# Rebalanced schedule of the DLRM tower: tail chunks, tile transposes, weight splits and product PSUM banks

A Trainium2 kernel in raw Bass, reviewed for correctness before it was run.

## The reference

~~~python
import numpy as np
import jax
import jax.numpy as jnp
def _softmax(x, axis=-1):
    return jax.nn.softmax(x, axis=axis)
def _gelu(x):
    return jax.nn.gelu(x, approximate=True)
def _silu(x):
    return jax.nn.silu(x)
def _sigmoid(x):
    return jax.nn.sigmoid(x)
def _layernorm(x, axis=-1, eps=1e-05):
    m = jnp.mean(x, axis=axis, keepdims=True)
    v = jnp.var(x, axis=axis, keepdims=True)
    return (x - m) / jnp.sqrt(v + eps)
def _scatter_add(tgt, idx, src, axis=0):
    return tgt.at[idx].add(src)
def _segment_sum(src, seg, n):
    return jax.ops.segment_sum(src, seg, n)
kernel_name = 'mk_dlrm_tower_d1_rec_r8_b48892'
def setup_inputs(seed: int=0):
    np.random.seed(seed)
    _w = jnp.asarray
    def _rec_inputs():
        import jax
        import jax.numpy as jnp
        _tk = jax.random.key(seed)
        ids = jnp.stack([jax.random.randint(jax.random.fold_in(_tk, 200 + f), (2048,), 0, v, jnp.int32) for f, v in enumerate([1000, 1000, 12500, 1250, 12500, 1250, 125000, 1000, 1000, 1250, 1000, 1250, 1000, 1000, 1000, 1250, 1000, 1000, 12500, 12500, 1000, 12500, 1000, 12500, 1250, 12500])], axis=1)
        tbl_0 = 0.05 * jax.random.normal(jax.random.fold_in(_tk, 500 + 0), (1000, 128), jnp.float32)
        tbl_1 = 0.05 * jax.random.normal(jax.random.fold_in(_tk, 500 + 1), (1000, 128), jnp.float32)
        tbl_2 = 0.05 * jax.random.normal(jax.random.fold_in(_tk, 500 + 2), (12500, 128), jnp.float32)
        tbl_3 = 0.05 * jax.random.normal(jax.random.fold_in(_tk, 500 + 3), (1250, 128), jnp.float32)
        tbl_4 = 0.05 * jax.random.normal(jax.random.fold_in(_tk, 500 + 4), (12500, 128), jnp.float32)
        tbl_5 = 0.05 * jax.random.normal(jax.random.fold_in(_tk, 500 + 5), (1250, 128), jnp.float32)
        tbl_6 = 0.05 * jax.random.normal(jax.random.fold_in(_tk, 500 + 6), (125000, 128), jnp.float32)
        tbl_7 = 0.05 * jax.random.normal(jax.random.fold_in(_tk, 500 + 7), (1000, 128), jnp.float32)
        tbl_8 = 0.05 * jax.random.normal(jax.random.fold_in(_tk, 500 + 8), (1000, 128), jnp.float32)
        tbl_9 = 0.05 * jax.random.normal(jax.random.fold_in(_tk, 500 + 9), (1250, 128), jnp.float32)
        tbl_10 = 0.05 * jax.random.normal(jax.random.fold_in(_tk, 500 + 10), (1000, 128), jnp.float32)
        tbl_11 = 0.05 * jax.random.normal(jax.random.fold_in(_tk, 500 + 11), (1250, 128), jnp.float32)
        tbl_12 = 0.05 * jax.random.normal(jax.random.fold_in(_tk, 500 + 12), (1000, 128), jnp.float32)
        tbl_13 = 0.05 * jax.random.normal(jax.random.fold_in(_tk, 500 + 13), (1000, 128), jnp.float32)
        tbl_14 = 0.05 * jax.random.normal(jax.random.fold_in(_tk, 500 + 14), (1000, 128), jnp.float32)
        tbl_15 = 0.05 * jax.random.normal(jax.random.fold_in(_tk, 500 + 15), (1250, 128), jnp.float32)
        tbl_16 = 0.05 * jax.random.normal(jax.random.fold_in(_tk, 500 + 16), (1000, 128), jnp.float32)
        tbl_17 = 0.05 * jax.random.normal(jax.random.fold_in(_tk, 500 + 17), (1000, 128), jnp.float32)
        tbl_18 = 0.05 * jax.random.normal(jax.random.fold_in(_tk, 500 + 18), (12500, 128), jnp.float32)
        tbl_19 = 0.05 * jax.random.normal(jax.random.fold_in(_tk, 500 + 19), (12500, 128), jnp.float32)
        tbl_20 = 0.05 * jax.random.normal(jax.random.fold_in(_tk, 500 + 20), (1000, 128), jnp.float32)
        tbl_21 = 0.05 * jax.random.normal(jax.random.fold_in(_tk, 500 + 21), (12500, 128), jnp.float32)
        tbl_22 = 0.05 * jax.random.normal(jax.random.fold_in(_tk, 500 + 22), (1000, 128), jnp.float32)
        tbl_23 = 0.05 * jax.random.normal(jax.random.fold_in(_tk, 500 + 23), (12500, 128), jnp.float32)
        tbl_24 = 0.05 * jax.random.normal(jax.random.fold_in(_tk, 500 + 24), (1250, 128), jnp.float32)
        tbl_25 = 0.05 * jax.random.normal(jax.random.fold_in(_tk, 500 + 25), (12500, 128), jnp.float32)
        _rk = jax.random.fold_in(_tk, 7)
        r_dense_features = -0.000292821 + 1.00034 * jax.random.normal(jax.random.fold_in(_rk, 101), (2048, 128), jnp.float32)
        W_top1 = 0.0405887 * jax.random.normal(jax.random.fold_in(_tk, 801), (607, 512), jnp.float32)
        W_top2 = 0.0441942 * jax.random.normal(jax.random.fold_in(_tk, 802), (512, 256), jnp.float32)
        W_top3 = 0.0625 * jax.random.normal(jax.random.fold_in(_tk, 803), (256, 1), jnp.float32)
        b_top1 = jnp.zeros((512,), jnp.float32)
        b_top2 = jnp.zeros((256,), jnp.float32)
        return (r_dense_features, ids, tbl_0, tbl_1, tbl_2, tbl_3, tbl_4, tbl_5, tbl_6, tbl_7, tbl_8, tbl_9, tbl_10, tbl_11, tbl_12, tbl_13, tbl_14, tbl_15, tbl_16, tbl_17, tbl_18, tbl_19, tbl_20, tbl_21, tbl_22, tbl_23, tbl_24, tbl_25, W_top1, b_top1, W_top2, b_top2, W_top3)
    r_dense_features, ids, tbl_0, tbl_1, tbl_2, tbl_3, tbl_4, tbl_5, tbl_6, tbl_7, tbl_8, tbl_9, tbl_10, tbl_11, tbl_12, tbl_13, tbl_14, tbl_15, tbl_16, tbl_17, tbl_18, tbl_19, tbl_20, tbl_21, tbl_22, tbl_23, tbl_24, tbl_25, W_top1, b_top1, W_top2, b_top2, W_top3 = _rec_inputs()
    def _L0_rec_setup():
        import jax, jax.numpy as jnp
        import numpy as np
        F = 26
        _TRIU_I, _TRIU_J = np.triu_indices(F + 1, k=1)
        key = jax.random.key(seed)
        k1, k2 = jax.random.split(key)
        B, D = (4096, 128)
        dense_features = jax.random.normal(k1, (B, D), dtype=jnp.float32)
        sparse_features = jax.random.normal(k2, (B, F, D), dtype=jnp.float32)
        return {'dense_features': dense_features, 'sparse_features': sparse_features}
    _L0_rec_all = _L0_rec_setup()
    _L0_rec_in = {k: v for k, v in _L0_rec_all.items() if k in ()}
    del _L0_rec_all
    return {'r_dense_features': r_dense_features, 'ids': ids, 'tbl_0': tbl_0, 'tbl_1': tbl_1, 'tbl_2': tbl_2, 'tbl_3': tbl_3, 'tbl_4': tbl_4, 'tbl_5': tbl_5, 'tbl_6': tbl_6, 'tbl_7': tbl_7, 'tbl_8': tbl_8, 'tbl_9': tbl_9, 'tbl_10': tbl_10, 'tbl_11': tbl_11, 'tbl_12': tbl_12, 'tbl_13': tbl_13, 'tbl_14': tbl_14, 'tbl_15': tbl_15, 'tbl_16': tbl_16, 'tbl_17': tbl_17, 'tbl_18': tbl_18, 'tbl_19': tbl_19, 'tbl_20': tbl_20, 'tbl_21': tbl_21, 'tbl_22': tbl_22, 'tbl_23': tbl_23, 'tbl_24': tbl_24, 'tbl_25': tbl_25, 'W_top1': W_top1, 'b_top1': b_top1, 'W_top2': W_top2, 'b_top2': b_top2, 'W_top3': W_top3}
def reference(r_dense_features, ids, tbl_0, tbl_1, tbl_2, tbl_3, tbl_4, tbl_5, tbl_6, tbl_7, tbl_8, tbl_9, tbl_10, tbl_11, tbl_12, tbl_13, tbl_14, tbl_15, tbl_16, tbl_17, tbl_18, tbl_19, tbl_20, tbl_21, tbl_22, tbl_23, tbl_24, tbl_25, W_top1, b_top1, W_top2, b_top2, W_top3):
    import jax
    import jax.numpy as jnp
    def _L0_rec_ref(dense_features, sparse_features):
        import jax, jax.numpy as jnp
        import numpy as np
        F = 26
        _TRIU_I, _TRIU_J = np.triu_indices(F + 1, k=1)
        combined = jnp.concatenate([dense_features[:, None, :], sparse_features], axis=1)
        interactions = jnp.einsum('bfd,bgd->bfg', combined, combined)
        interactions_flat = interactions[:, _TRIU_I, _TRIU_J]
        return jnp.concatenate([dense_features, interactions_flat], axis=1)
    e = jnp.stack([tbl_0[ids[:, 0]], tbl_1[ids[:, 1]], tbl_2[ids[:, 2]], tbl_3[ids[:, 3]], tbl_4[ids[:, 4]], tbl_5[ids[:, 5]], tbl_6[ids[:, 6]], tbl_7[ids[:, 7]], tbl_8[ids[:, 8]], tbl_9[ids[:, 9]], tbl_10[ids[:, 10]], tbl_11[ids[:, 11]], tbl_12[ids[:, 12]], tbl_13[ids[:, 13]], tbl_14[ids[:, 14]], tbl_15[ids[:, 15]], tbl_16[ids[:, 16]], tbl_17[ids[:, 17]], tbl_18[ids[:, 18]], tbl_19[ids[:, 19]], tbl_20[ids[:, 20]], tbl_21[ids[:, 21]], tbl_22[ids[:, 22]], tbl_23[ids[:, 23]], tbl_24[ids[:, 24]], tbl_25[ids[:, 25]]], axis=1)
    z = _L0_rec_ref(r_dense_features, e)
    z = z.reshape(z.shape[0], -1)
    h = jnp.concatenate([z, r_dense_features], axis=1)
    h = jnp.maximum(h @ W_top1 + b_top1, 0.0)
    h = jnp.maximum(h @ W_top2 + b_top2, 0.0)
    y = h @ W_top3
    return y
_drawn_inputs = setup_inputs
def setup_inputs(seed=0):
    import zlib
    import numpy as np
    out = dict(_drawn_inputs(seed))
    spreads = {'b_top1': (0.0, 0.1), 'b_top2': (0.0, 0.1)}
    factors = {}
    for name, (base, spread) in spreads.items():
        noise = np.random.default_rng([zlib.crc32(name.encode()), seed]).standard_normal(out[name].shape)
        drawn = base * np.exp(spread * noise) if base else spread * noise
        out[name] = jnp.asarray(drawn.astype(out[name].dtype))
    for name, factor in factors.items():
        out[name] = (out[name] * factor).astype(out[name].dtype)
    return out
~~~

## The kernel before

This version passed the check below.

~~~python
from contextlib import ExitStack
import concourse.bass as bass
from concourse import mybir
F32 = mybir.dt.float32
F16 = mybir.dt.float16
F32R = mybir.dt.float32r
I32 = mybir.dt.int32
ALU = mybir.AluOpType
ACT = mybir.ActivationFunctionType
P = 128
BATCH, D = 2048, 128
VOCAB = [1000, 1000, 12500, 1250, 12500, 1250, 125000, 1000, 1000, 1250, 1000, 1250, 1000,
         1000, 1000, 1250, 1000, 1000, 12500, 12500, 1000, 12500, 1000, 12500, 1250, 12500]
H1, H2 = 512, 256
SLOTS = len(VOCAB) + 1
COLS = SLOTS - 1
PAIRS = SLOTS * COLS // 2
PAIR_START = [c * COLS - c * (c - 1) // 2 for c in range(COLS)]
PICKED = [12, 13, 14, 16, 17, 22]
NX = len(PICKED)
ROWS = 1000
VP, VQ = 125, ROWS // 125
assert all(VOCAB[f] == ROWS for f in PICKED)
HI, LO = 0, 1
BATCHES = [(0, 1, 4), (4, 1, 4), (8, 1, 4), (12, 4, 2), (19, 1, 4), (24, 1, 3)]
NB = len(BATCHES)
HB = NB // 2
assert NB % 2 == 0
ARRIVING = [s + k * step for s, step, count in BATCHES for k in range(count)]
PLACE = [sum(x[2] for x in BATCHES[:b]) for b in range(NB)]
NG = len(ARRIVING) - 1
assert sorted(ARRIVING + [f + 1 for f in PICKED]) == list(range(SLOTS))
TILES = BATCH // P
TP = 2
PHASES = TILES // TP
NS = TP * P
RING = 4
ROUNDS = TILES // RING
assert RING == 2 * TP
GT = P // 4
GROUPS = TP * GT
PITCH = 32
KZ = PAIRS // 3
M1, M2 = H1 // P, H2 // P
PIECES = NX + 4
U_Z, U_ZT, U_H1, U_H2 = 0, 4, 6, 8
USES = 9
V, S = 0, 1
EMPTIER = [S, V, S, V, V, V, S, S, S]
CHUNKS = [range(0, 4), range(0), range(4, 6), range(6, 7), range(7, 8), range(8, 9)]
assert len(CHUNKS) == NX
FIRST_TILE = [range(0), range(0), range(0, 1), range(1, 3), range(3, 5), range(5, 6)]
SECOND_TILE = [range(0, 1), range(1, 3), range(3, 4), range(4, 5), range(5, 6)]
SECOND_AT_START = [range(0)] * 4 + [range(NB)]
assert len(FIRST_TILE) == NX
def even(batches):
    return [b for b in batches if b % 2 == 0]
def odd(batches):
    return [b for b in batches if b % 2 == 1]
def emptied(engine, uses):
    return sum(e == engine for e in EMPTIER[:uses])
def dlrm_tower(nc, dense, ids, tables, w1_in, b1_in, w2_in, b2_in, w3_in, out):
    with ExitStack() as ctx:
        def sb(name, shape, dt):
            return ctx.enter_context(nc.sbuf_tensor(name, shape, dt))
        def psum(name, shape):
            return ctx.enter_context(nc.psum_tensor(name, shape, F32))
        def sem(name):
            return ctx.enter_context(nc.semaphore(name))
        ident = sb("ident", [P, P], F32)
        ident16 = sb("ident16", [P, P], F16)
        vocab_i = sb("vocab_i", [P, VQ], I32)
        vocab_f = sb("vocab_f", [P, VQ], F32)
        ids_all = sb("ids_all", [P, TILES, len(VOCAB)], I32)
        ids16 = sb("ids16", [P, NX, TILES], F16)
        ids_phase = sb("ids_phase", [P, NX, TP], F16)
        ids_tile = sb("ids_tile", [P, RING, len(VOCAB)], I32)
        arrived = sb("arrived", [P, RING, NG + 1, D], F32)
        cols = sb("cols", [P, TP, P, PITCH], F32)
        pairs = sb("pairs", [GROUPS, 4, PAIRS], F32)
        ids_wide = sb("ids_wide", [P, 2, NS], F16)
        onehot = sb("onehot", [P, 2, VQ, NS], F32R)
        table = sb("table", [P, NX, 2, VQ * D], F32R)
        h1_full = sb("h1_full", [P, M1, NS], F32)
        h2 = sb("h2", [P, M2, NS], F32)
        w1 = sb("w1", [P, 2, 4, M1, P], F32R)
        w2 = sb("w2", [P, 2, M1, M2, P], F32R)
        with nc.sbuf_tensor("prod", [P, COLS, GROUPS], F32) as prod:
            pass
        h1 = sb("h1", [P, 2, M1, NS], F32R)
        with nc.sbuf_tensor("raw", [P, 2, VQ * D], F32) as raw:
            pass
        pairs_t = sb("pairs_t", [P, 2, 3, NS], F32R)
        dense_t = sb("dense_t", [P, 2, NS], F32R)
        w3 = sb("w3", [P, M2], F32)
        b1 = sb("b1", [P, M1], F32)
        b2 = sb("b2", [P, M2], F32)
        y_all = sb("y_all", [P, TILES], F32)
        ps_ids = psum("ps_ids", [P, NS])
        ps_pick_y = psum("ps_pick_y", [P, 2, NS])
        ps_pick, ps_y = ps_pick_y[:, 0, :], ps_pick_y[:, 1, 0:TP]
        ps_tr = psum("ps_tr", [P, 2, 4 * P])
        ps_prod = psum("ps_prod", [P, 4, 4, P])
        s_raw = [sem("s_raw0"), sem("s_raw1")]
        s_sum = sem("s_sum")
        s_hi = sem("s_hi")
        s_lo = sem("s_lo")
        s_ids = sem("s_ids")
        s_ids16 = sem("s_ids16")
        s_ident = sem("s_ident")
        s_ident0 = sem("s_ident0")
        s_const = sem("s_const")
        s_small = sem("s_small")
        s_zero = sem("s_zero")
        s_phase = sem("s_phase")
        s_idt = [sem(f"s_idt{k}") for k in range(RING)]
        s_dense = [sem(f"s_dense{k}") for k in range(RING)]
        s_rows = [sem(f"s_rows{k}") for k in range(RING)]
        s_wide_ps = sem("s_wide_ps")
        s_wide = sem("s_wide")
        s_onehot = sem("s_onehot")
        s_pick = sem("s_pick")
        s_picked = sem("s_picked")
        s_tr = sem("s_tr")
        s_cols = [sem("s_cols_v"), sem("s_cols_s")]
        s_prod_ps = sem("s_prod_ps")
        s_prod = [sem("s_prod_v"), sem("s_prod_s")]
        s_dense_hi = sem("s_dense_hi")
        s_dense_lo = sem("s_dense_lo")
        s_pairs_hi = sem("s_pairs_hi")
        s_h1_hi = sem("s_h1_hi")
        s_h1_lo = sem("s_h1_lo")
        s_tail_ps = sem("s_tail_ps")
        s_tail = [sem("s_tail_v"), sem("s_tail_s")]
        s_y_ps = sem("s_y_ps")
        s_y = sem("s_y")
        s_turn = sem("s_turn")
        s_turn_pe = sem("s_turn_pe")
        s_out = sem("s_out")
        ids_rows = ids.rearrange("(p t) f -> p t f", t=TILES)
        dense_rows = dense.rearrange("(p t) d -> p t d", t=TILES)
        def batch_columns(t, b):
            s0, step, count = BATCHES[b]
            return cols[:, t, :, s0:s0 + (count - 1) * step + 1:step].rearrange("d p s -> d s p")
        def empty_batch(engine, copy, me, n, t, b):
            count = BATCHES[b][2]
            engine.wait_ge(s_tr, (n * TP + t) * NB + b + 1)
            copy(batch_columns(t, b), ps_tr[:, b % 2, 0:count * P].rearrange("d (s p) -> d s p", s=count)
                 ).then_inc(s_cols[me], 1)
        def empty_products(copy, t, h, done):
            b = 2 * (h % 2)
            g = t * GT + 8 * h
            for j in range(4):
                at = slice(32 * j, 32 * j + 32)
                for_j = ps_prod[at, b:b + 2, :, j * COLS:(j + 1) * COLS].rearrange("r b g c -> r (b g) c")
                last = copy(prod[at, :, g:g + 8].rearrange("r c g -> r g c"), for_j)
            last.then_inc(done, 1)
        def empty_pairs(copy, u, done):
            for c in range(8 * u, min(8 * u + 8, COLS)):
                half = slice(GROUPS * (c % 2), GROUPS * (c % 2) + GROUPS)
                bank = ps_prod[half, u % 4, (c % 8) // 2].rearrange("g (j r) -> g j r", j=4)
                start, n = PAIR_START[c], COLS - c
                last = copy(pairs[:, :, start:start + n], bank[:, :, c + 1:SLOTS])
            last.then_inc(done, 1)
        def pair_rows(u):
            thirds = range(2) if u == U_ZT else range(2, 3)
            bank = ps_prod[0:KZ, u % 4].rearrange("k a b -> k (a b)")[:, 0:len(thirds) * NS]
            return thirds, bank.rearrange("k (z j g) -> k z j g", z=len(thirds), j=4)
        def pair_part(part, thirds):
            dst = pairs_t[0:KZ, part, thirds[0]:thirds[-1] + 1, :]
            return dst.rearrange("k z (g j) -> k z j g", j=4)
        def piece(i):
            buf = raw[:, i % 2, :]
            if i < NX:
                return buf[0:VP], table[0:VP, i, HI, :], table[0:VP, i, LO, :]
            if i < NX + 3:
                k0, count, rows = [(0, 1, P), (1, 2, KZ), (3, 1, KZ)][i - NX]
                src = buf[0:rows, 0:count * H1].rearrange("p (k j m) -> p k m j", k=count, m=M1)
                return src, w1[0:rows, HI, k0:k0 + count], w1[0:rows, LO, k0:k0 + count]
            src = buf.rearrange("p (k j m) -> p k m j", k=M1, m=M2)
            return src, w2[:, HI], w2[:, LO]
        block = ctx.enter_context(nc.Block())
        @block.sync
        def _(sp):
            sp.dma_start(ids_all[:], ids_rows).then_inc(s_ids, 16)
            def load_tile(r, k, first):
                if not first:
                    sp.wait_ge(s_rows[k], 16 * NG * r)
                sp.dma_start(ids_tile[:, k, :], ids_rows[:, bass.ds(r * RING + k, 1), :].rearrange("p a f -> p (a f)")
                             ).then_inc(s_idt[k], 16)
                if not first:
                    sp.wait_ge(s_tr, (r - 1) * RING * NB + (k + 1) * NB)
                sp.dma_start(arrived[:, k, 0, :], dense_rows[:, bass.ds(r * RING + k, 1), :].rearrange("p a d -> p (a d)")
                             ).then_inc(s_dense[k], 16)
            def load_piece(i):
                if i >= 2:
                    sp.wait_ge(s_lo, i - 1)
                buf = raw[:, i % 2, :]
                if i < NX:
                    sp.dma_start(buf[0:VP], tables[PICKED[i]].rearrange("(p q) d -> p (q d)", q=VQ)
                                 ).then_inc(s_raw[i % 2], 16)
                elif i == NX:
                    sp.dma_start(buf[:, 0:H1], w1_in[0:D, :]).then_inc(s_raw[i % 2], 16)
                    sp.dma_start(buf[:, H1:2 * H1], w1_in[D + PAIRS:, :]).then_inc(s_raw[i % 2], 16)
                elif i < NX + 3:
                    k0, count = [(0, 2), (2, 1)][i - NX - 1]
                    sp.dma_start(buf[0:KZ, 0:count * H1].rearrange("p (k h) -> p k h", k=count),
                                 w1_in[D + k0 * KZ:D + (k0 + count) * KZ, :].rearrange("(k p) h -> p k h", p=KZ)
                                 ).then_inc(s_raw[i % 2], 16)
                else:
                    sp.dma_start(buf, w2_in.rearrange("(p m) h -> p (m h)", m=M1)).then_inc(s_raw[i % 2], 16)
            load_tile(0, 0, True)
            load_piece(0)
            load_tile(0, 1, True)
            sp.dma_start(w3[:], w3_in.rearrange("(p m) o -> p (m o)", m=M2)).then_inc(s_small, 16)
            sp.dma_start(b1[:], b1_in.rearrange("(p m) -> p m", m=M1)).then_inc(s_small, 16)
            sp.dma_start(b2[:], b2_in.rearrange("(p m) -> p m", m=M2)).then_inc(s_small, 16)
            for i in range(1, PIECES):
                load_piece(i)
                if i < RING - 1:
                    load_tile(0, i + 1, True)
            with sp.Fori(1, ROUNDS) as r:
                for k in range(RING):
                    load_tile(r, k, False)
            sp.wait_ge(s_y, PHASES)
            sp.dma_start(out.rearrange("(p t) o -> p (t o)", t=TILES), y_all[:]).then_inc(s_out, 16)
            sp.wait_ge(s_out, 16)
        @block.gpsimd
        def _(pool):
            nc.gpsimd.memset(ident[:], 0.0).then_inc(s_ident0, 1)
            pool.wait_ge(s_ident0, 1)
            nc.gpsimd.affine_select(out=ident[:], in_=ident[:], compare_op=ALU.not_equal, fill=1.0, base=0,
                                    pattern=[[-1, P]], channel_multiplier=1).then_inc(s_ident, 1)
            nc.gpsimd.iota(vocab_i[:], pattern=[[1, VQ]], base=0, channel_multiplier=VQ).then_inc(s_ident, 1)
            def gather_tile(r, k, first):
                pool.wait_ge(s_idt[k], 16 * (r + 1))
                if not first:
                    pool.wait_ge(s_tr, (r - 1) * RING * NB + (k + 1) * NB)
                    pool.sem_inc(s_turn, 1)
                for a in range(1, NG + 1):
                    f = ARRIVING[a] - 1
                    pool.indirect_dma_start(arrived[:, k, a, :], None, tables[f],
                                            bass.IndirectOffsetOnAxis(ids_tile[:, k, f:f + 1], 0)
                                            ).then_inc(s_rows[k], 16)
            for k in range(RING):
                gather_tile(0, k, True)
            with pool.Fori(1, ROUNDS) as r:
                for k in range(RING):
                    gather_tile(r, k, False)
        @block.tensor
        def _(pe):
            def spread_ids(n, i):
                if i == 0:
                    pe.wait_ge(s_phase, n + 1)
                if not (isinstance(n, int) and n == 0 and i == 0):
                    pe.wait_ge(s_wide, n * NX + i)
                for t in range(TP):
                    last = nc.tensor.matmul(ps_ids[:, t * P:(t + 1) * P],
                                            ids_phase[:, i, t:t + 1].to_broadcast([P, P]), ident16[:],
                                            start=True, stop=True)
                last.then_inc(s_wide_ps, 1)
            def pick_rows(n, i, first):
                pe.wait_ge(s_onehot, (n * NX + i + 1) * VQ)
                if not (first and i == 0):
                    pe.wait_ge(s_picked, n * NX + i)
                if first:
                    pe.wait_ge(s_lo, i + 1)
                if i == 0 and not (isinstance(n, int) and n < 2):
                    pe.wait_ge(s_y, n - 1)
                for q in range(VQ):
                    for part in (HI, LO):
                        last = nc.tensor.matmul(ps_pick, table[0:VP, i, part, q * D:(q + 1) * D],
                                                onehot[0:VP, i % 2, q, :],
                                                start=(q == 0 and part == 0), stop=(q == VQ - 1 and part == LO))
                last.then_inc(s_pick, 1)
            def transpose_batch(r, q, t, b):
                k = q * TP + t
                if b == 0:
                    pe.wait_ge(s_rows[k], 16 * NG * (r + 1))
                    pe.wait_ge(s_dense[k], 16 * (r + 1))
                if not (isinstance(r, int) and r == 0 and k == 0 and b < 2):
                    pe.wait_ge(s_cols[b % 2], (r * RING + k) * HB + b // 2)
                for s in range(BATCHES[b][2]):
                    last = nc.tensor.transpose(ps_tr[:, b % 2, s * P:(s + 1) * P],
                                               arrived[:, k, PLACE[b] + s, :], ident[:])
                last.then_inc(s_tr, 1)
            def multiply_tile(r, q, t, first):
                n = 2 * r + q
                for e in (V, S):
                    pe.wait_ge(s_cols[e], (n * TP + t + 1) * HB)
                if t == 0:
                    pe.wait_ge(s_picked, (n + 1) * NX)
                    if first:
                        pe.wait_ge(s_zero, 1)
                    else:
                        pe.wait_ge(s_tail[V], n * emptied(V, USES))
                        pe.wait_ge(s_tail[S], n * emptied(S, USES))
                for h in range(4):
                    if not (first and t == 0 and h < 2):
                        pe.wait_ge(s_prod[h % 2], (n * TP + t) * 2 + h // 2)
                    for g in range(8):
                        s = 4 * (8 * h + g)
                        dst = ps_prod[:, 2 * (h % 2) + g // 4, g % 4, 0:4 * COLS]
                        last = nc.tensor.matmul(dst, cols[:, t, s:s + 4, :].rearrange("d p s -> d (p s)"),
                                                cols[:, t, s:s + 4, 0:COLS], start=True, stop=True)
                    last.then_inc(s_prod_ps, 1)
                    if t == 0:
                        for b in (SECOND_AT_START if first else SECOND_TILE)[h + 1]:
                            transpose_batch(r, q, 1, b)
            def layer(dst, weights, inputs):
                parts = [(HI, HI), (HI, LO), (LO, HI)]
                for k, (w, x) in enumerate(zip(weights, inputs)):
                    for a, b in parts:
                        last = nc.tensor.matmul(dst, w[:, a], x[:, b], start=(k == 0 and (a, b) == parts[0]),
                                                stop=(k == len(inputs) - 1 and (a, b) == parts[-1]))
                return last
            def tail(n, chunk):
                base = [n * emptied(e, USES) for e in (V, S)]
                for u in CHUNKS[chunk]:
                    bank = ps_prod[:, u % 4].rearrange("p a b -> p (a b)")
                    if u >= 4:
                        e = EMPTIER[u - 4]
                        pe.wait_ge(s_tail[e], base[e] + emptied(e, u - 3))
                    if u == U_Z:
                        pe.wait_ge(s_prod[0], (n + 1) * TP * 2)
                        pe.wait_ge(s_prod[1], (n + 1) * TP * 2)
                    if u in (U_ZT, U_H1):
                        pe.wait_ge(s_tail[V], base[V] + emptied(V, u))
                        pe.wait_ge(s_tail[S], base[S] + emptied(S, u))
                    if U_ZT <= u < U_H1:
                        pe.sem_inc(s_turn_pe, 1)
                    if u == U_H1:
                        pe.wait_ge(s_dense_lo, n + 1)
                    if u == U_H2:
                        pe.wait_ge(s_h1_lo, (n + 1) * M1)
                    if u < U_ZT:
                        for c in range(8 * u, min(8 * u + 8, COLS), 2):
                            last = nc.tensor.transpose(ps_prod[:, u % 4, (c % 8) // 2, :],
                                                       prod[:, c:c + 2, :].rearrange("r c g -> r (c g)"), ident[:])
                    elif u < U_H1:
                        thirds, dst = pair_rows(u)
                        for z, k in enumerate(thirds):
                            for j in range(4):
                                last = nc.tensor.transpose(dst[:, z, j, :], pairs[:, j, k * KZ:(k + 1) * KZ],
                                                           ident[0:GROUPS, 0:GROUPS])
                    elif u < U_H2:
                        for z in range(2):
                            m = 2 * (u - U_H1) + z
                            last = layer(bank[:, z * NS:(z + 1) * NS],
                                         [w1[:, :, 0, m, :]] + [w1[0:KZ, :, k + 1, m, :] for k in range(3)],
                                         [dense_t[:]] + [pairs_t[0:KZ, :, k, :] for k in range(3)])
                    else:
                        for m in range(M2):
                            last = layer(bank[:, m * NS:(m + 1) * NS],
                                         [w2[:, :, k, m, :] for k in range(M1)], [h1[:, :, k, :] for k in range(M1)])
                    last.then_inc(s_tail_ps, 1)
            def third_layer(n):
                pe.wait_ge(s_tail[S], (n + 1) * emptied(S, USES))
                if not (isinstance(n, int) and n == 0):
                    pe.wait_ge(s_y, n)
                for t in range(TP):
                    for k in range(M2):
                        last = nc.tensor.matmul(ps_y[:, t:t + 1], h2[:, k, t * P:(t + 1) * P], w3[:, k:k + 1],
                                                start=(k == 0), stop=(k == M2 - 1))
                last.then_inc(s_y_ps, 1)
            def picks(r, q, first):
                n = 2 * r + q
                for i in range(NX):
                    if i + 2 < NX:
                        spread_ids(n, i + 2)
                    pick_rows(n, i, first)
                    for b in FIRST_TILE[i]:
                        transpose_batch(r, q, 0, b)
                    if not first:
                        tail(n - 1, i)
            def tiles(r, q, first, last):
                n = 2 * r + q
                for t in range(TP):
                    if not last:
                        spread_ids(n + 1, t)
                    if t == 0:
                        for b in (SECOND_AT_START if first else SECOND_TILE)[0]:
                            transpose_batch(r, q, 1, b)
                    multiply_tile(r, q, t, first)
                    if t == 0 and not first:
                        third_layer(n - 1)
            pe.wait_ge(s_const, 2)
            spread_ids(0, 0)
            spread_ids(0, 1)
            picks(0, 0, True)
            tiles(0, 0, True, False)
            pe.wait_ge(s_small, 16 * 3)
            pe.wait_ge(s_lo, PIECES)
            picks(0, 1, False)
            with pe.Fori(1, ROUNDS) as r:
                tiles(r - 1, 1, False, False)
                picks(r, 0, False)
                tiles(r, 0, False, False)
                picks(r, 1, False)
            tiles(ROUNDS - 1, 1, False, True)
            for chunk in range(len(CHUNKS)):
                tail(PHASES - 1, chunk)
            third_layer(PHASES - 1)
        @block.vector
        def _(dve):
            copy = nc.vector.tensor_copy
            def one_hot(n, i, first):
                for q in range(VQ):
                    if q == 0:
                        dve.wait_ge(s_wide, n * NX + i + 1)
                        if not (first and i < 2):
                            dve.wait_ge(s_pick, n * NX + i - 1)
                    nc.vector.tensor_scalar(onehot[0:VP, i % 2, q, :], ids_wide[0:VP, i % 2, :],
                                            vocab_f[0:VP, q:q + 1], None, ALU.is_equal).then_inc(s_onehot, 1)
            def split_piece(i):
                src, hi, lo = piece(i)
                if i == NX:
                    dve.wait_ge(s_raw[i % 2], 16 * (i // 2 + 2))
                    nc.vector.tensor_tensor(raw[:, i % 2, 0:H1], raw[:, i % 2, 0:H1], raw[:, i % 2, H1:2 * H1],
                                            ALU.add).then_inc(s_sum, 1)
                dve.wait_ge(s_hi, i + 1)
                nc.vector.tensor_tensor(lo, src, hi.bitcast(F32), ALU.subtract).then_inc(s_lo, 1)
            def empty_tail(n, chunk):
                for u in CHUNKS[chunk]:
                    bank = ps_prod[:, u % 4].rearrange("p g c -> p (g c)")
                    if U_H1 <= u < U_H2:
                        for m in range(2 * (u - U_H1), 2 * (u - U_H1) + 2):
                            dve.wait_ge(s_h1_hi, n * M1 + m + 1)
                            nc.vector.tensor_tensor(h1[:, LO, m, :], h1_full[:, m, :], h1[:, HI, m, :].bitcast(F32),
                                                    ALU.subtract).then_inc(s_h1_lo, 1)
                    if EMPTIER[u] != V:
                        continue
                    dve.wait_ge(s_tail_ps, n * USES + u + 1)
                    if u < U_ZT:
                        empty_pairs(copy, u, s_tail[V])
                    else:
                        thirds, src = pair_rows(u)
                        dve.wait_ge(s_pairs_hi, n * 2 + (u - U_ZT) + 1)
                        for z, k in enumerate(thirds):
                            last = nc.vector.tensor_tensor(pair_part(LO, [k])[:, 0], src[:, z],
                                                           pair_part(HI, [k])[:, 0].bitcast(F32), ALU.subtract)
                        last.then_inc(s_tail[V], 1)
            def empty_results(n):
                dve.wait_ge(s_y_ps, n + 1)
                copy(y_all[:, bass.ds(n * TP, TP)], ps_y).then_inc(s_y, 1)
            def stage_ids(n):
                if not (isinstance(n, int) and n == 0):
                    dve.wait_ge(s_wide_ps, n * NX)
                copy(ids_phase[:], ids16[:, :, bass.ds(n * TP, TP)]).then_inc(s_phase, 1)
            def picks(n, first):
                for i in range(NX):
                    if first and 0 < i < NX - 1:
                        split_piece(i + 1)
                    if i + 2 < NX:
                        one_hot(n, i + 2, first)
                    for b in even(FIRST_TILE[i]):
                        empty_batch(dve, copy, V, n, 0, b)
                    if not first:
                        empty_tail(n - 1, i)
                if first:
                    for i in range(NX, PIECES):
                        split_piece(i)
            def tiles(n, first, last):
                second = SECOND_AT_START if first else SECOND_TILE
                if not last:
                    stage_ids(n + 1)
                for b in even(second[0]):
                    empty_batch(dve, copy, V, n, 1, b)
                for t in range(TP):
                    for h in (0, 2):
                        dve.wait_ge(s_prod_ps, n * TP * 4 + 4 * t + h + 1)
                        empty_products(copy, t, h, s_prod[0])
                        if t == 0:
                            for b in even(second[h + 1]) + even(second[h + 2]):
                                empty_batch(dve, copy, V, n, 1, b)
                        if not first and (t, h) == (1, 0):
                            empty_results(n - 1)
                        if not last and (t, h) in ((0, 2), (1, 0)):
                            one_hot(n + 1, t, False)
                dve.wait_ge(s_dense_hi, n + 1)
                nc.vector.tensor_tensor(dense_t[:, LO].rearrange("d (t p) -> d t p", t=TP), cols[:, :, :, 0],
                                        dense_t[:, HI].bitcast(F32).rearrange("d (t p) -> d t p", t=TP),
                                        ALU.subtract).then_inc(s_dense_lo, 1)
            dve.wait_ge(s_ident, 2)
            copy(ident16[:], ident[:]).then_inc(s_const, 1)
            nc.vector.memset(cols[:, :, :, SLOTS:PITCH], 0.0).then_inc(s_zero, 1)
            copy(vocab_f[:], vocab_i[:]).then_inc(s_const, 1)
            dve.wait_ge(s_ids, 16)
            for i, f in enumerate(PICKED):
                copy(ids16[:, i, :], ids_all[:, :, f]).then_inc(s_ids16, 1)
            dve.wait_ge(s_ids16, NX)
            dve.wait_ge(s_const, 2)
            dve.wait_ge(s_small, 16 * 3)
            stage_ids(0)
            split_piece(0)
            one_hot(0, 0, True)
            split_piece(1)
            one_hot(0, 1, True)
            picks(0, True)
            tiles(0, True, False)
            picks(1, False)
            with dve.Fori(2, PHASES) as n:
                tiles(n - 1, False, False)
                picks(n, False)
            tiles(PHASES - 1, False, True)
            for chunk in range(len(CHUNKS)):
                empty_tail(PHASES - 1, chunk)
            empty_results(PHASES - 1)
        @block.scalar
        def _(act):
            copy = nc.scalar.copy
            def widen(n, i, first):
                act.wait_ge(s_wide_ps, n * NX + i + 1)
                if not (first and i < 2):
                    act.wait_ge(s_onehot, (n * NX + i - 1) * VQ)
                copy(ids_wide[:, i % 2, :], ps_ids[:]).then_inc(s_wide, 1)
            def split_piece(i):
                src, hi, lo = piece(i)
                if i == NX:
                    act.wait_ge(s_sum, 1)
                else:
                    act.wait_ge(s_raw[i % 2], 16 * (i // 2 + 1 + (i > NX and (i - NX) % 2 == 0)))
                copy(hi, src).then_inc(s_hi, 1)
            def empty_tail(n, chunk):
                for u in CHUNKS[chunk]:
                    bank = ps_prod[:, u % 4].rearrange("p g c -> p (g c)")
                    if U_ZT <= u < U_H1:
                        thirds, src = pair_rows(u)
                        act.wait_ge(s_tail_ps, n * USES + u + 1)
                        for z, k in enumerate(thirds):
                            last = copy(pair_part(HI, [k])[:, 0], src[:, z])
                        last.then_inc(s_pairs_hi, 1)
                    if EMPTIER[u] != S:
                        continue
                    act.wait_ge(s_tail_ps, n * USES + u + 1)
                    if u < U_ZT:
                        empty_pairs(copy, u, s_tail[S])
                    elif u == U_H2:
                        for m in range(M2):
                            last = nc.scalar.activation(h2[:, m, :], bank[:, m * NS:(m + 1) * NS], ACT.Relu,
                                                        bias=b2[:, m:m + 1])
                        last.then_inc(s_tail[S], 1)
                    else:
                        tiles = range(2 * (u - U_H1), 2 * (u - U_H1) + 2)
                        for z, m in enumerate(tiles):
                            last = nc.scalar.activation(h1_full[:, m, :], bank[:, z * NS:(z + 1) * NS], ACT.Relu,
                                                        bias=b1[:, m:m + 1])
                        last.then_inc(s_tail[S], 1)
                        act.wait_ge(s_tail[S], n * emptied(S, USES) + emptied(S, u + 1))
                        for m in tiles:
                            copy(h1[:, HI, m, :], h1_full[:, m, :]).then_inc(s_h1_hi, 1)
            def picks(n, first):
                for i in range(NX):
                    if first and 0 < i < NX - 1:
                        split_piece(i + 1)
                    if i + 2 < NX:
                        widen(n, i + 2, first)
                    act.wait_ge(s_pick, n * NX + i + 1)
                    copy(cols[:, :, :, PICKED[i] + 1], ps_pick.rearrange("d (t p) -> d t p", t=TP)
                         ).then_inc(s_picked, 1)
                    for b in odd(FIRST_TILE[i]):
                        empty_batch(act, copy, S, n, 0, b)
                    if not first:
                        empty_tail(n - 1, i)
                if first:
                    for i in range(NX, PIECES):
                        split_piece(i)
            def tiles(n, first, last):
                second = SECOND_AT_START if first else SECOND_TILE
                for t in range(TP):
                    if not last:
                        widen(n + 1, t, False)
                    for b in odd(second[0]) if t == 0 else ():
                        empty_batch(act, copy, S, n, 1, b)
                    for h in range(4):
                        if h % 2:
                            act.wait_ge(s_prod_ps, n * TP * 4 + 4 * t + h + 1)
                            empty_products(copy, t, h, s_prod[1])
                        if t == 0:
                            for b in odd(second[h + 1]):
                                empty_batch(act, copy, S, n, 1, b)
                if first:
                    act.wait_ge(s_lo, PIECES)
                copy(dense_t[:, HI].rearrange("d (t p) -> d t p", t=TP), cols[:, :, :, 0]).then_inc(s_dense_hi, 1)
            act.wait_ge(s_small, 16 * 3)
            split_piece(0)
            widen(0, 0, True)
            split_piece(1)
            widen(0, 1, True)
            picks(0, True)
            tiles(0, True, False)
            picks(1, False)
            with act.Fori(2, PHASES) as n:
                tiles(n - 1, False, False)
                picks(n, False)
            tiles(PHASES - 1, False, True)
            for chunk in range(len(CHUNKS)):
                empty_tail(PHASES - 1, chunk)
def kernel(**inputs):
    import numpy as _np
    import concourse.bacc as _bacc
    from concourse import mybir as _mybir
    from concourse.bass_utils import run_bass_kernel_spmd as _run
    nc = _bacc.Bacc("TRN2", target_bir_lowering=False, num_devices=1)
    arrays, args = {}, {}
    names = ["r_dense_features", "ids"] + [f"tbl_{f}" for f in range(len(VOCAB))]
    for name in names + ["W_top1", "b_top1", "W_top2", "b_top2", "W_top3"]:
        a = _np.ascontiguousarray(inputs[name])
        arrays[f"in_{name}_dram"] = a
        args[name] = nc.dram_tensor(f"in_{name}_dram", a.shape, _mybir.dt.from_np(a.dtype), kind="ExternalInput").ap()
    out = nc.dram_tensor("out_0_dram", (BATCH, 1), F32, kind="ExternalOutput").ap()
    dlrm_tower(nc, args["r_dense_features"], args["ids"], [args[f"tbl_{f}"] for f in range(len(VOCAB))],
               args["W_top1"], args["b_top1"], args["W_top2"], args["b_top2"], args["W_top3"], out)
    r = _run(nc, [arrays], core_ids=[0])
    return r.results[0]["out_0_dram"]
~~~

## The change

The change evens out the work of each pick step. The four product-transposing tail uses are spread over two chunks, the transpose batches of both tiles are redistributed, and one one-hot build moves behind the tail emptying. In the first phase the gathered rows of tile 0 are consumed only after all picks, and the last weight splits are interleaved with the products. Even product groups now use PSUM banks 2–3 and odd groups banks 0–1, so the next phase's first products can start while ScalarE is still emptying the second-layer result from bank 0.

~~~diff
--- before.py
+++ after.py
@@ -46,13 +46,14 @@
 U_Z, U_ZT, U_H1, U_H2 = 0, 4, 6, 8
 USES = 9
 V, S = 0, 1
 EMPTIER = [S, V, S, V, V, V, S, S, S]
-CHUNKS = [range(0, 4), range(0), range(4, 6), range(6, 7), range(7, 8), range(8, 9)]
+CHUNKS = [range(0, 2), range(2, 4), range(4, 6), range(6, 7), range(7, 8), range(8, 9)]
 assert len(CHUNKS) == NX
-FIRST_TILE = [range(0), range(0), range(0, 1), range(1, 3), range(3, 5), range(5, 6)]
-SECOND_TILE = [range(0, 1), range(1, 3), range(3, 4), range(4, 5), range(5, 6)]
-SECOND_AT_START = [range(0)] * 4 + [range(NB)]
+FIRST_TILE = [range(0), range(0), range(0, 1), range(1, 3), range(3, 4), range(4, 6)]
+FIRST_AT_START = [range(0)] * (NX - 1) + [range(NB)]
+SECOND_TILE = [range(0, 1), range(1, 3), range(3, 5), range(5, 6), range(0)]
+SECOND_LATE = [range(0)] * 4 + [range(NB)]
 assert len(FIRST_TILE) == NX
 def even(batches):
     return [b for b in batches if b % 2 == 0]
 def odd(batches):
@@ -147,9 +148,9 @@
             engine.wait_ge(s_tr, (n * TP + t) * NB + b + 1)
             copy(batch_columns(t, b), ps_tr[:, b % 2, 0:count * P].rearrange("d (s p) -> d s p", s=count)
                  ).then_inc(s_cols[me], 1)
         def empty_products(copy, t, h, done):
-            b = 2 * (h % 2)
+            b = 2 - 2 * (h % 2)
             g = t * GT + 8 * h
             for j in range(4):
                 at = slice(32 * j, 32 * j + 32)
                 for_j = ps_prod[at, b:b + 2, :, j * COLS:(j + 1) * COLS].rearrange("r b g c -> r (b g) c")
@@ -283,9 +284,9 @@
                 for s in range(BATCHES[b][2]):
                     last = nc.tensor.transpose(ps_tr[:, b % 2, s * P:(s + 1) * P],
                                                arrived[:, k, PLACE[b] + s, :], ident[:])
                 last.then_inc(s_tr, 1)
-            def multiply_tile(r, q, t, first):
+            def multiply_tile(r, q, t, first, second):
                 n = 2 * r + q
                 for e in (V, S):
                     pe.wait_ge(s_cols[e], (n * TP + t + 1) * HB)
                 if t == 0:
@@ -293,20 +294,22 @@
                     if first:
                         pe.wait_ge(s_zero, 1)
                     else:
                         pe.wait_ge(s_tail[V], n * emptied(V, USES))
+                        pe.wait_ge(s_tail[S], n * emptied(S, USES) - 1)
+                for h in range(4):
+                    if not first and t == 0 and h == 1:
                         pe.wait_ge(s_tail[S], n * emptied(S, USES))
-                for h in range(4):
                     if not (first and t == 0 and h < 2):
                         pe.wait_ge(s_prod[h % 2], (n * TP + t) * 2 + h // 2)
                     for g in range(8):
                         s = 4 * (8 * h + g)
-                        dst = ps_prod[:, 2 * (h % 2) + g // 4, g % 4, 0:4 * COLS]
+                        dst = ps_prod[:, 2 - 2 * (h % 2) + g // 4, g % 4, 0:4 * COLS]
                         last = nc.tensor.matmul(dst, cols[:, t, s:s + 4, :].rearrange("d p s -> d (p s)"),
                                                 cols[:, t, s:s + 4, 0:COLS], start=True, stop=True)
                     last.then_inc(s_prod_ps, 1)
                     if t == 0:
-                        for b in (SECOND_AT_START if first else SECOND_TILE)[h + 1]:
+                        for b in second[h + 1]:
                             transpose_batch(r, q, 1, b)
             def layer(dst, weights, inputs):
                 parts = [(HI, HI), (HI, LO), (LO, HI)]
                 for k, (w, x) in enumerate(zip(weights, inputs)):
@@ -368,21 +371,22 @@
                 for i in range(NX):
                     if i + 2 < NX:
                         spread_ids(n, i + 2)
                     pick_rows(n, i, first)
-                    for b in FIRST_TILE[i]:
+                    for b in (FIRST_AT_START if first else FIRST_TILE)[i]:
                         transpose_batch(r, q, 0, b)
                     if not first:
                         tail(n - 1, i)
             def tiles(r, q, first, last):
                 n = 2 * r + q
+                second = SECOND_LATE if first or last else SECOND_TILE
                 for t in range(TP):
                     if not last:
                         spread_ids(n + 1, t)
                     if t == 0:
-                        for b in (SECOND_AT_START if first else SECOND_TILE)[0]:
+                        for b in second[0]:
                             transpose_batch(r, q, 1, b)
-                    multiply_tile(r, q, t, first)
+                    multiply_tile(r, q, t, first, second)
                     if t == 0 and not first:
                         third_layer(n - 1)
             pe.wait_ge(s_const, 2)
             spread_ids(0, 0)
@@ -448,21 +452,22 @@
                     dve.wait_ge(s_wide_ps, n * NX)
                 copy(ids_phase[:], ids16[:, :, bass.ds(n * TP, TP)]).then_inc(s_phase, 1)
             def picks(n, first):
                 for i in range(NX):
-                    if first and 0 < i < NX - 1:
+                    if first and i > 0:
                         split_piece(i + 1)
-                    if i + 2 < NX:
+                    if i + 2 < NX and i != 2:
                         one_hot(n, i + 2, first)
-                    for b in even(FIRST_TILE[i]):
+                    for b in even((FIRST_AT_START if first else FIRST_TILE)[i]):
                         empty_batch(dve, copy, V, n, 0, b)
                     if not first:
                         empty_tail(n - 1, i)
+                    if i + 2 < NX and i == 2:
+                        one_hot(n, i + 2, first)
                 if first:
-                    for i in range(NX, PIECES):
-                        split_piece(i)
+                    split_piece(NX + 1)
             def tiles(n, first, last):
-                second = SECOND_AT_START if first else SECOND_TILE
+                second = SECOND_LATE if first or last else SECOND_TILE
                 if not last:
                     stage_ids(n + 1)
                 for b in even(second[0]):
                     empty_batch(dve, copy, V, n, 1, b)
@@ -474,8 +479,10 @@
                             for b in even(second[h + 1]) + even(second[h + 2]):
                                 empty_batch(dve, copy, V, n, 1, b)
                         if not first and (t, h) == (1, 0):
                             empty_results(n - 1)
+                        if first and h == 2:
+                            split_piece(NX + 2 + t)
                         if not last and (t, h) in ((0, 2), (1, 0)):
                             one_hot(n + 1, t, False)
                 dve.wait_ge(s_dense_hi, n + 1)
                 nc.vector.tensor_tensor(dense_t[:, LO].rearrange("d (t p) -> d t p", t=TP), cols[:, :, :, 0],
@@ -550,24 +557,23 @@
                         for m in tiles:
                             copy(h1[:, HI, m, :], h1_full[:, m, :]).then_inc(s_h1_hi, 1)
             def picks(n, first):
                 for i in range(NX):
-                    if first and 0 < i < NX - 1:
+                    if first and i > 0:
                         split_piece(i + 1)
                     if i + 2 < NX:
                         widen(n, i + 2, first)
                     act.wait_ge(s_pick, n * NX + i + 1)
                     copy(cols[:, :, :, PICKED[i] + 1], ps_pick.rearrange("d (t p) -> d t p", t=TP)
                          ).then_inc(s_picked, 1)
-                    for b in odd(FIRST_TILE[i]):
+                    for b in odd((FIRST_AT_START if first else FIRST_TILE)[i]):
                         empty_batch(act, copy, S, n, 0, b)
                     if not first:
                         empty_tail(n - 1, i)
                 if first:
-                    for i in range(NX, PIECES):
-                        split_piece(i)
+                    split_piece(NX + 1)
             def tiles(n, first, last):
-                second = SECOND_AT_START if first else SECOND_TILE
+                second = SECOND_LATE if first or last else SECOND_TILE
                 for t in range(TP):
                     if not last:
                         widen(n + 1, t, False)
                     for b in odd(second[0]) if t == 0 else ():
@@ -575,8 +581,10 @@
                     for h in range(4):
                         if h % 2:
                             act.wait_ge(s_prod_ps, n * TP * 4 + 4 * t + h + 1)
                             empty_products(copy, t, h, s_prod[1])
+                        if first and h == 3:
+                            split_piece(NX + 2 + t)
                         if t == 0:
                             for b in odd(second[h + 1]):
                                 empty_batch(act, copy, S, n, 1, b)
                 if first:
~~~

## The check

The check is the build for the chip, then a run in the instruction-level simulator with its race detector on. The run must end, and the outputs must be finite and agree with the reference within bounds. The ways it can end:

A. it passes
B. a data race: two accesses to the same memory (SBUF, PSUM or DRAM) that nothing orders, a PSUM bank conflict among them
C. a semaphore race: a wait that different increments can meet, or an increment or clear that is not ordered with a wait and can change what the wait sees
D. deadlock or hang: instructions wait on each other for ever, whether the build finds the cycle, the simulator stops, or the run times out
E. NaN or inf turns up in an output or on the way
F. wrong values: finite, but they differ from the reference by more than the check allows
G. a read of memory that was never written or still holds another tile's data, or an access out of bounds
H. the build refuses the kernel: no space, an operand or instruction that the hardware rules do not allow, or a check of the builder such as low-precision accumulation
I. the chip stops the program with an error

## The review, before the run

**1. Product banks and the relaxed wait (least trusted).** PE writes `2 - 2 * (h % 2) + g // 4` and the copies read `b = 2 - 2 * (h % 2)`, so the two sides agree. Each phase adds 5 to `s_tail[S]` (uses 0, 2, 6, 7, 8) and 4 to `s_tail[V]` (uses 1, 3, 4, 5).
- Group h=0 waits for `n * emptied(S, USES) - 1`, which is 5(n-1)+4, so uses 6 and 7 in banks 2 and 3 are empty. Only use 8 in bank 0 may still be read.
- Group h=1 enters banks 0–1 after the full 5n. Use 5 in bank 1 is covered by `s_tail[V] >= 4n`.
- ScalarE on bank 0 and PE on banks 2–3 never share a bank. VectorE reads only 2–3 and ScalarE only 0–1 during products.

**2. `h1` over `prod`.** `prod` is released before `h1` is allocated, so they alias. VectorE's first product copy can now run before ScalarE has emptied use 8, whose matmuls read `h1`.
- The copy waits on `s_prod_ps`, raised by an h=0 matmul that PE issues after use 8. By the Trainium skill's TensorE page, matmuls finish in program order, so the `h1` reads are done. The kernel already relies on this wherever only `last` carries an increment.
- Earlier writes to `h1` are ordered too. Use 8 waits for `s_h1_lo`, which follows `s_h1_hi`.
- ScalarE's remaining use-8 work reads bank 0 and writes `h2`, not `prod`.

**3. `raw` over `pairs_t` and `dense_t`.** The sizes are 8192 bytes against 6144+2048, so `w3` and the biases lie outside. Splits 8 and 9 now run during `tiles(0)`. The first `dense_t` write still follows `act.wait_ge(s_lo, PIECES)`, and VectorE's follows `s_dense_hi`. `pairs_t` is written later still.

**4. Split counts.** Both engines do pieces 0 and 1, then 2–6 at i=1..5, then 7, then 8 and 9 through `NX + 2 + t`. That is ten pieces in order.
- Raw totals: piece 6 needs 80 on `s_raw[0]`, and 48+32 arrives. Piece 8 needs 96, piece 7 needs 64 and piece 9 needs 80; all match.
- `load_piece(8)` needs `s_lo >= 7` and `load_piece(9)` needs 8. Both are reached before ScalarE waits for the data.
- Piece 6 sits before the pick wait at i=5. VectorE's sum depends on no pick there, so there is no cycle.

**5. Progress of the first phase.** PE issues tile 1's batches after h=3. ScalarE does its h=3 products, then split 8, then batches 1, 3, 5. VectorE does batches 0, 2, 4, then split 8. ScalarE's split needs only an already permitted load, so batch 3 follows. Split 9 on VectorE waits for ScalarE's h=3 of t=1, and PE needs only `s_prod[1] >= 3` for that group.

**6. Progress of the steady phase.** PE's order is T0, h0, T1, T2, h1, T3, T4, h2, T5, h3. VectorE empties 0, h0, 2, 4, h2; ScalarE empties 1, h1, 3, 5, h3. Every wait points backwards. `SECOND_LATE if first or last` is the same on all three engines.

**7. Tail chunks.** Use 4 waits for two V and two S empties, supplied by chunks 0 and 1 at i=0 and i=1. Moving uses 2 and 3 to i=1 keeps all `prod` reads ahead of ScalarE's `h1` write, which waits for use 6.

**8. `one_hot(n, 4)` moved.** It is first needed by `pick_rows(n, 4)`. `widen(n, 4)` needs 6n+3 one-hots and `widen(n, 5)` needs 6n+4; neither counts the moved one. The order of increments is unchanged.

**9. Same-engine read after write.** VectorE reads slot 0 of `cols` that it wrote itself, through `s_cols`, the PE product and `s_prod_ps`. The late batches keep that chain.

Checked safe: the `s_tr` order across tiles and ring reuse; `ps_pick`/`ps_y` sharing a bank, guarded by `s_picked` and `s_y`; lengths of the schedule lists; no leftover use of `SECOND_AT_START`. Arithmetic and coverage of every PSUM read are unchanged.

Chances: A 88%, B 5%, C 1%, D 3%, E 0.5%, F 1%, G 0.5%, H 0.5%, I 0.5%.

Forecast: A.

## The result

The version passed the check.

## An earlier try

An earlier version of this change deadlocked:

~~~text
DeadlockException: Deadlock detected!
simulate(): machine quiescent with 39 timeline(s) still parked — deadlock:
  core 0 I-1318: parked on DeviceAcquire { device: Engine { engine: PE, component: WAIT_STAGE }, role: OTHER, parts: DeviceParts { mask: 65535, mode: 0 } }
  core 0 I-1318: parked on SemWait { wait: SyncWait { sync_type: semaphore, id: 135, ant_name: Some("s_prod_s"), wait_mode: sem_ge_reg, wait_value: None, wait_reg: Some("PE_tmp_1306") }, receive_overhead_ns: 29 }
  core 0 I-1319: parked on DeviceAcquire { device: Engine { engine: PE, component: WAIT_STAGE }, role: OTHER, parts: DeviceParts { mask: 65535, mode: 0 } }
  core 0 I-1320: parked on DeviceAcquire { device: Engine { engine: PE, component: WAIT_STAGE }, role: OTHER, parts: DeviceParts { mask: 65535, mode: 0 } }
  core 0 I-1321: parked on DeviceAcquire { device: Engine { engine: PE, component: WAIT_STAGE }, role: OTHER, parts: DeviceParts { mask: 65535, mode: 0 } }
  core 0 I-1322: parked on DeviceAcquire { device: Engine { engine: PE, component: WAIT_STAGE }, role: OTHER, parts: DeviceParts { mask: 65535, mode: 0 } }
[cut]
~~~

From that version to this one:

~~~diff
--- before.py
+++ after.py
@@ -285,7 +285,7 @@
                     last = nc.tensor.transpose(ps_tr[:, b % 2, s * P:(s + 1) * P],
                                                arrived[:, k, PLACE[b] + s, :], ident[:])
                 last.then_inc(s_tr, 1)
-            def multiply_tile(r, q, t, first, last):
+            def multiply_tile(r, q, t, first, second):
                 n = 2 * r + q
                 for e in (V, S):
                     pe.wait_ge(s_cols[e], (n * TP + t + 1) * HB)
@@ -308,7 +308,7 @@
                                                 cols[:, t, s:s + 4, 0:COLS], start=True, stop=True)
                     last.then_inc(s_prod_ps, 1)
                     if t == 0:
-                        for b in (SECOND_LATE if first or last else SECOND_TILE)[h + 1]:
+                        for b in second[h + 1]:
                             transpose_batch(r, q, 1, b)
             def layer(dst, weights, inputs):
                 parts = [(HI, HI), (HI, LO), (LO, HI)]
@@ -378,13 +378,14 @@
                         tail(n - 1, i)
             def tiles(r, q, first, last):
                 n = 2 * r + q
+                second = SECOND_LATE if first or last else SECOND_TILE
                 for t in range(TP):
                     if not last:
                         spread_ids(n + 1, t)
                     if t == 0:
-                        for b in (SECOND_LATE if first or last else SECOND_TILE)[0]:
+                        for b in second[0]:
                             transpose_batch(r, q, 1, b)
-                    multiply_tile(r, q, t, first, last)
+                    multiply_tile(r, q, t, first, second)
                     if t == 0 and not first:
                         third_layer(n - 1)
             pe.wait_ge(s_const, 2)
~~~

## Why

**The tile-1 transpose schedule.** This is the place the earlier try decides. PE, VectorE and ScalarE must take their batch order from the same list.

The earlier `multiply_tile` took a parameter `last` and chose `(SECOND_LATE if first or last else SECOND_TILE)[h + 1]`. In the same loop it bound `last = nc.tensor.matmul(...)`. After group h=0 the name held an instruction, which counts as true, so PE read `SECOND_LATE` in every phase. In the phases between the first and the last, the other engines, and PE's own step 0 in `tiles`, read `SECOND_TILE`. Phase 0 hid this because `first` selects `SECOND_LATE` anyway.

Phase 1 (n=1), tile 0, in code order:
- PE: batch 0 of tile 1, groups h=0, 1, 2, the wait before h=3, and only then further batches.
- ScalarE: batch 1, then the h=1 products, then batches 3 and 5.

ScalarE's batch 1 needs `s_tr` at (1·2+1)·6+1+1 = 20. Three tiles and one batch give 19, and PE's next raise stands after h=3. PE's h=3 needs `s_prod[1]` at (1·2+0)·2+1 = 5. Phase 0 gave 4, and the fifth increment stands after ScalarE's batch 1. Each waits for something the other does later.

The tool text shows PE parked on `s_prod_s` with `sem_ge_reg`, which fits phase 1 as the first half-trip of `Fori`. The text is cut and shows no ScalarE or VectorE line, so their side is counted from the code.

The present version sets `second = SECOND_LATE if first or last else SECOND_TILE` in `tiles`, where nothing rebinds `last`, and passes `second` on. PE then issues batches 1 and 2 after h=0, ahead of the h=3 wait, and this version runs to the end.

**The relaxed wait.** Group h=0 now waits for `n * emptied(S, USES) - 1`, that is 5n−1. In order, ScalarE empties uses 0, 2, 6, 7, 8, so 5n−1 leaves only use 8 open, in bank 0. Group h=0 writes `2 - 2 * (h % 2) + g // 4`, which is banks 2 and 3. Banks 0 and 1 are entered at h=1, behind the full 5n. Keeping the old bank order with the shorter wait would let PE write bank 0 while ScalarE reads it (not run).

**`prod` over `h1`.** `prod` leaves its scope before `h1` is allocated, so they may share bytes. VectorE's first product copy waits for `s_prod_ps`. The h=0 matmuls that raise it come after use 8 on PE, so the `h1` reads are over. The writes to `h1` end before use 8, by `pe.wait_ge(s_h1_lo, (n + 1) * M1)`.

**Late weight splits.** Pieces 8 and 9 are now split during `tiles(0)`. `pairs_t` and `dense_t` are allocated after `raw` is released and may share its bytes, and the first write of `dense_t` still stands behind `act.wait_ge(s_lo, PIECES)`. Without that wait the write could meet a piece still being read (not run). Both engines make ten splits, in the same order.

**The pair uses.** `CHUNKS` now puts uses 2 and 3 in chunk 1. They read `prod`, and use 4 still waits for the phase's first two S and first two V empties, so the transposes finish before `h1` is written from use 6 on.

**Not settled.** The runs decide the schedule slip and the whole. They do not test the shortened wait, the bank swap or the moved `one_hot` one at a time. They also do not show whether the new order is faster.

## On a chip

The pass shows ordering and values in the simulator, not the chip's timing. By the Trainium skill's PSUM page the chip does not arbitrate two engines on one bank and quadrant but reports an error, so the bank split at h=0 must hold under any timing; that it does rests on the code's waits. Nothing shown is a chip run of this kernel.

## The review in hindsight

The forecast was right. Two steps decided it. One counted the five ScalarE empties, finding that after 5n−1 "Only use 8 in bank 0 may still be read". The other wrote out, for all three engines, the order of batches and groups in the steady phase and concluded "Every wait points backwards".

That second count is the one that separates this version from the deadlocked one. In the earlier try PE's order would have read T0, h0, h1, h2, h3, T0 and onward, against ScalarE's 1, h1, 3, 5, h3, and the cycle shows at once.

One gap is real but harmless here. The review says the choice `SECOND_LATE if first or last` "is the same on all three engines". It does not say why PE's copy of the choice is safe, although `multiply_tile` still binds `last` to a matmul. The closing line is `second` being computed in `tiles` and passed as an argument, which the review does not quote.

## What to carry to other kernels

When several engines follow one schedule list, compute the choice of list once per step, and look for a flag name that a loop in the same function binds again, as `last = nc.tensor.matmul(...)` did. Write out each engine's order for a steady phase as well as the first: here the first phase took the same list either way and hid the slip. When a wait is shortened by one, list which uses the missing count stands for and check that any access to their banks and aliased buffers before the full wait is ordered in some other way, as the first `prod` copy is here by `s_prod_ps`.
